# A change to a kernel

A Trainium2 kernel in raw Bass. Each change is traced through the code before it is run; then its result is given, and at the end why.

## The reference

~~~python
import numpy as np
import jax
import jax.numpy as jnp
def _softmax(x, axis=-1):
    return jax.nn.softmax(x, axis=axis)
def _gelu(x):
    return jax.nn.gelu(x, approximate=True)
def _silu(x):
    return jax.nn.silu(x)
def _sigmoid(x):
    return jax.nn.sigmoid(x)
def _layernorm(x, axis=-1, eps=1e-05):
    m = jnp.mean(x, axis=axis, keepdims=True)
    v = jnp.var(x, axis=axis, keepdims=True)
    return (x - m) / jnp.sqrt(v + eps)
def _scatter_add(tgt, idx, src, axis=0):
    return tgt.at[idx].add(src)
def _segment_sum(src, seg, n):
    return jax.ops.segment_sum(src, seg, n)
kernel_name = 'mk_adj_resnorm_d1_adj_r2_c253b2'
def setup_inputs(seed: int=0):
    np.random.seed(seed)
    _w = jnp.asarray
    def _rec_inputs():
        import jax
        import jax.numpy as jnp
        _gk = jax.random.key(seed)
        x = -0.0005207 + 1.001 * jax.random.normal(jax.random.fold_in(_gk, 1), (8192, 128), jnp.float32)
        _w = (1.0 + jnp.arange(8192, dtype=jnp.float32)) ** (-0.5)
        _w = _w / _w.mean()
        _pij = jnp.clip(0.00195312 * _w[:, None] * _w[None, :], 0.0, 1.0)
        _a = jax.random.uniform(jax.random.fold_in(_gk, 2), (8192, 8192)) < _pij
        adj = _a.astype(jnp.int32)
        return (x, adj)
    x, adj = _rec_inputs()
    def _L0_gnn_setup():
        import jax, jax.numpy as jnp
        import numpy as np
        ALPHA = 0.2
        MASK_VAL = -9000000000000000.0
        key = jax.random.key(seed)
        k1, k2, k3, k4 = jax.random.split(key, 4)
        N, Fin, Fout = (4096, 128, 128)
        h = jax.random.normal(k1, (N, Fin), dtype=jnp.float32)
        adj = jax.random.randint(k2, (N, N), 0, 2, dtype=jnp.int32)
        W = jax.random.normal(k3, (Fin, Fout), dtype=jnp.float32) * 0.06
        a = jax.random.normal(k4, (2 * Fout, 1), dtype=jnp.float32) * 0.06
        return {'h': h, 'adj': adj, 'W': W, 'a': a}
    _L0_gnn_all = _L0_gnn_setup()
    _L0_gnn_in = {k: v for k, v in _L0_gnn_all.items() if k in ('W', 'a')}
    del _L0_gnn_all
    return {'x': x, 'adj': adj, 'L0_gnn_W': _L0_gnn_in['W'], 'L0_gnn_a': _L0_gnn_in['a']}
def reference(x, adj, L0_gnn_W, L0_gnn_a):
    import jax
    import jax.numpy as jnp
    def _L0_gnn_ref(h, adj, W, a):
        import jax, jax.numpy as jnp
        import numpy as np
        ALPHA = 0.2
        MASK_VAL = -9000000000000000.0
        Fout = W.shape[1]
        Wh = h @ W
        a1, a2 = (a[:Fout, 0], a[Fout:, 0])
        e = (Wh @ a1)[:, None] + (Wh @ a2)[None, :]
        e = jnp.where(e > 0, e, ALPHA * e)
        e = jnp.where(adj > 0, e, MASK_VAL)
        attention = jax.nn.softmax(e, axis=1)
        h_prime = attention @ Wh
        return jax.nn.elu(h_prime)
    x = _layernorm(x + _L0_gnn_ref(x, adj, L0_gnn_W, L0_gnn_a), axis=-1)
    return x
_drawn_inputs = setup_inputs
def setup_inputs(seed=0):
    import zlib
    import numpy as np
    out = dict(_drawn_inputs(seed))
    spreads = {}
    factors = {}
    for name, (base, spread) in spreads.items():
        noise = np.random.default_rng([zlib.crc32(name.encode()), seed]).standard_normal(out[name].shape)
        drawn = base * np.exp(spread * noise) if base else spread * noise
        out[name] = jnp.asarray(drawn.astype(out[name].dtype))
    for name, factor in factors.items():
        out[name] = (out[name] * factor).astype(out[name].dtype)
    return out
~~~

## The kernel

This version passes the check below. Parts that the changes do not touch are left out, as marked.

~~~python
from contextlib import ExitStack
import concourse.bass as bass
from concourse import mybir
ALU = mybir.AluOpType
ACT = mybir.ActivationFunctionType
F32 = mybir.dt.float32
F16 = mybir.dt.float16
I32 = mybir.dt.int32
U8 = mybir.dt.uint8
F8 = mybir.dt.float8e4
AX = mybir.AxisListType
RMAX = bass.bass_isa.ReduceOp.max
P = 128
LEAK = 0.2
LN_EPS = 1e-5
TINY = 1e-30
V_TOP = 16384.0
MASKED = -9e15
NARROW = 8.0
def gat_kernel(nc, x, adj, W, a, out):
    N, D = x.shape
    assert D == P and N % 512 == 0
    RB = 4
    GROUP = RB * P
    NG = N // GROUP
    NC = N // P
    UC = 2
    SC = 4
    SLABS = NC // SC
    RING = 4
    MB = 4
    KB = 2
    TB = 4
    SIDE_BITS = (0x01010101, 0x02020202)
    STEEP = 1e30
    IB = 4
    PB = 4
    AHEAD = 2
    C1 = D + 1
    CW = D + 2
    XR = 4
    VQ = NC // SC
    SLAB = SC * GROUP
    with ExitStack() as ctx:
        def sb(name, shape, dt):
            return ctx.enter_context(nc.sbuf_tensor(name, shape, dt))
        def ps(name, shape, dt):
            return ctx.enter_context(nc.psum_tensor(name, shape, dt))
        def sem(name):
            return ctx.enter_context(nc.semaphore(name))
# ... lines 51 to 58 left out
        V = values[:, :].rearrange("p (c k w) -> p c k w", k=4, w=C1)
# ... lines 60 to 62 left out
        alpha = sb("alpha", [P, NC], F32)
        beta = sb("beta", [P, NC], F32)
        ident = sb("ident", [P, P], F32)
        wh_max = sb("wh_max", [P, 1], F32)
        mean_wh = sb("mean_wh", [P, D], F32)
# ... lines 68 to 99 left out
        T_MAX, WH_MAX, T_MIN_NEG, T_NEG, T_NEG_LEAK, WH_INV, TO_TOP, TO_MEAN, RANGE, NARROW_F = (
# ... lines 101 to 106 left out
        def pos_words(g, k):
            return (words if g else first_words)[:, k * W4:(k + 1) * W4]
        def neg_words(g, k):
            return pos_words(g, PB + k)
        def sides(words_of):
            return words_of.rearrange("p (c q w) -> p q c w", c=SC, q=2)
        neg_part, mix = (scratch[:, k * RB * C1:(k + 1) * RB * C1].rearrange("p (r w) -> p r w", w=C1)
                         for k in range(2))
        wide = scratch[:, 2 * RB * C1:]
        x_res, fill, h, hneg, hpos, y_out = (
            wide[:, k * GROUP:(k + 1) * GROUP].rearrange("p (r d) -> p r d", d=D) for k in range(6))
        rest_part = sb("rest_part", [P, RB, C1], F32)
        empty = sb("empty", [P, RB], F32)
        den = sb("den", [P, RB], F32)
        rden = sb("rden", [P, RB], F32)
        rscale = sb("rscale", [P, RB], F32)
        bn = sb("bn", [P, RB, 6], F32)
        mv = sb("mv", [P, RB, 2], F32)
        numbers = sb("numbers", [P, 3], F32)
        veps = sb("veps", [P, RB], F32)
        rstd = sb("rstd", [P, RB], F32)
# ... lines 128 to 130 left out
        acc = [ps(f"acc{r}", [P, 512], F32) for r in range(RB)]
# ... lines 132 to 138 left out
        x_res_landed = sem("x_res_landed")
        out_stored = sem("out_stored")
# ... lines 141 to 171 left out
        neg_ready = sem("neg_ready")
# ... lines 173 to 182 left out
        sums_done = sem("sums_done")
        part_ready = sem("part_ready")
        mix_ready = sem("mix_ready")
        total_ready = sem("total_ready")
        den_ready = sem("den_ready")
        inverse_ready = sem("inverse_ready")
        h_ready = sem("h_ready")
        elu_parts = sem("elu_parts")
        res_ready = sem("res_ready")
        bn_done = sem("bn_done")
        rstd_ready = sem("rstd_ready")
        last_step = sem("last_step")
        mv_ready = sem("mv_ready")
        y_ready = sem("y_ready")
        pool_step = sem("pool_step")
        adj_pairs = adj.rearrange("(q p h) m -> p q h m", p=P, h=2)
        adj_rows = adj.rearrange("(r p) m -> p r m", p=P)
        x_rows = x.rearrange("(r p) d -> p r d", p=P)
        out_rows = out.rearrange("(r p) d -> p r d", p=P)
        def path_of(eng):
            eng.wait_ge(narrow_ready, 1)
            return eng.value_load(narrow[0:1, 0:1], min_val=0, max_val=1)
        block = ctx.enter_context(nc.Block())
        @block.sync
        def _(sp):
            def load_x(b, k, first):
                if not first:
                    sp.wait_ge(xt_ready, b * XR + k - XR + 1)
                sp.dma_start(x_nat[k], x_rows[:, bass.ds((b * XR + k) * RB, RB), :]).then_inc(x_landed[k], 16)
            for k in range(XR):
                load_x(0, k, True)
            with sp.Fori(1, NG // XR) as b:
                for k in range(XR):
                    load_x(b, k, False)
            def load_slab(g, m, k, first):
                if not first:
                    sp.wait_ge(mask_ready, g * SLABS + m - RING + 1)
                for q in range(2):
                    sp.dma_start(slab[k][:, q, :, :],
                                 adj_pairs[:, 2 * g + q, :, bass.ds(m * (SC * P), SC * P)]
                                 ).then_inc(slab_landed[k], 16)
            for k in range(RING):
                load_slab(0, k, k, True)
            with sp.If(path_of(sp) == 1):
                with sp.Fori(1, SLABS // RING) as b:
                    for k in range(RING):
                        load_slab(0, b * RING + k, k, False)
                with sp.Fori(1, NG) as g:
                    with sp.Fori(0, SLABS // RING) as b:
                        for k in range(RING):
                            load_slab(g, b * RING + k, k, False)
            with sp.Else():
                for k in range(RING):
                    sp.wait_ge(slab_landed[k], 32)
                sp.wait_ge(mask_ready, AHEAD)
                sp.dma_start(adj_row, adj_rows[:, 0, :]).then_inc(row_landed, 16)
                with sp.Fori(1, NC) as i:
                    sp.wait_ge(scores_ready, i)
                    sp.dma_start(adj_row, adj_rows[:, bass.ds(i, 1), :]).then_inc(row_landed, 16)
            sp.wait_ge(out_stored, 16 * (NG + 1))
        @block.gpsimd
        def _(pool):
            nc.gpsimd.memset(ones[:, :], 1.0).then_inc(pool_step, 1)
            nc.gpsimd.memset(ident[:, :], 0.0).then_inc(pool_step, 1)
            pool.wait_ge(pool_step, 2)
            nc.gpsimd.affine_select(out=ident[:, :], in_=ident[:, :], compare_op=ALU.not_equal, fill=1.0,
                                    base=0, pattern=[[-1, P]], channel_multiplier=1).then_inc(consts_ready, 1)
            pool.wait_ge(consts_ready, 1)
            nc.gpsimd.tensor_copy(ident_h[:, :], ident[:, :]).then_inc(consts_ready, 1)
            for k, value in enumerate((-1.0, LN_EPS, -0.5)):
                ins = nc.gpsimd.memset(numbers[:, k:k + 1], value)
            ins.then_inc(consts_ready, 1)
            pool.wait_ge(pmax_in, 3)
            nc.gpsimd.partition_all_reduce(stat[:, 3:6], stat[:, 0:3], P, RMAX).then_inc(pmax_out, 1)
            pool.wait_ge(qs_ready, 2)
            def high_values(m):
                cs = slice(m * SC, (m + 1) * SC)
                nc.gpsimd.tensor_tensor(V[:, cs, 2, :], wh[:, cs, 0:C1],
                                        q2[:, cs].unsqueeze(2).broadcast_to([P, SC, C1]), ALU.mult
                                        ).then_inc(high_pool, 1)
            for m in range(VQ):
                high_values(m)
            def rows(m):
                return m.unsqueeze(2).broadcast_to([P, RB, D])
            def number(k, shape):
                ap = numbers[:, k:k + 1]
                return ap.unsqueeze(2).broadcast_to(shape) if len(shape) == 3 else ap.broadcast_to(shape)
            tt = nc.gpsimd.tensor_tensor
            full, few = [P, RB, D], [P, RB]
            STEPS = 7
            def epilogue(g):
                base = 2 + g * STEPS
                n = [0]
                def chain(ins):
                    ins.then_inc(pool_step, 1)
                    n[0] += 1
                    pool.wait_ge(pool_step, base + n[0])
                pool.wait_ge(inverse_ready, 2 * g + 2)
                chain(tt(fill[:, :, :], mean_wh[:, :].unsqueeze(1).broadcast_to(full), rows(empty[:, :]), ALU.mult))
                chain(tt(fill[:, :, :], fill[:, :, :], mix[:, :, 0:D], ALU.add))
                chain(tt(rscale[:, :], rden[:, :], wh_max[:, 0:1].broadcast_to(few), ALU.mult))
                tt(h[:, :, :], fill[:, :, :], rows(rscale[:, :]), ALU.mult).then_inc(h_ready, 1)
                pool.wait_ge(elu_parts, 3 * g + 3)
                chain(tt(h[:, :, :], hneg[:, :, :], number(0, full), ALU.add))
                chain(tt(h[:, :, :], h[:, :, :], hpos[:, :, :], ALU.add))
                pool.wait_ge(x_res_landed, 16 * (g + 1))
                tt(h[:, :, :], h[:, :, :], x_res[:, :, :], ALU.add).then_inc(res_ready, 1)
                pool.wait_ge(mv_ready, g + 1)
                chain(tt(veps[:, :], mv[:, :, 1], number(1, few), ALU.add))
                tt(rstd[:, :], veps[:, :], number(2, few), ALU.pow)
                if type(g) is not int or g > 0:
                    pool.wait_ge(out_stored, 16 * g)
                chain(tt(y_out[:, :, :], h[:, :, :], rows(mv[:, :, 0]), ALU.subtract))
                tt(y_out[:, :, :], y_out[:, :, :], rows(rstd[:, :]), ALU.mult).then_inc(y_ready, 1)
                assert n[0] == STEPS, n[0]
            epilogue(0)
            with pool.Fori(1, NG - 1) as g:
                epilogue(g)
            pool.wait_ge(mv_ready, NG)
            tt(veps[:, :], mv[:, :, 1], number(1, few), ALU.add).then_inc(pool_step, 1)
            pool.wait_ge(pool_step, 2 + (NG - 1) * STEPS + 1)
            tt(rstd[:, :], veps[:, :], number(2, few), ALU.pow).then_inc(rstd_ready, 1)
        @block.scalar
        def _(act):
            act.dma_start(w_in[:, 0:D], W).then_inc(w_in_landed, 16)
            act.dma_start(a_in[:, :], a.rearrange("(k p) o -> p (k o)", p=P),
                          allow_slow_non_contiguous=True).then_inc(w_in_landed, 16)
            def turn_x(g, k):
                act.wait_ge(xt_ready, g + 1)
                if not (type(g) is int and g < 2):
                    act.wait_ge(wh_ready, g - 1)
                nc.scalar.copy(x_t[k][:, :], p_xt[k]).then_inc(xt_copied, 1)
            def keep_wh(g, k):
                act.wait_ge(wh_ready, g + 1)
                if not (type(g) is int and g < 2):
                    act.wait_ge(srow_ready, g - 1)
                half = p_wh[k][1].rearrange("p (c w) -> p c w", w=CW)
                nc.scalar.copy(s_cols[k][:, 2:4], half[:, :, D + 1]).then_inc(s_cols_act, 1)
                nc.scalar.copy(wh[:, bass.ds(g * RB + 2, 2), :], half).then_inc(wh_act, 1)
            def keep_s(g, k):
                act.wait_ge(srow_ready, g + 1)
                nc.scalar.copy(s_row[:, bass.ds(g * GROUP, GROUP)], p_srow[k]).then_inc(srow_copied, 1)
# ... lines 325 to 339 left out
            def normalize(n, m, first):
                act.wait_ge(slab_landed[m % RING], 32 * (n // RING + 1))
                if not first:
                    act.wait_ge(pack_ready, n - MB + 1)
                nc.scalar.activation(mask[m % MB], slab[m % RING], ACT.Sign).then_inc(mask_ready, 1)
            for m in range(AHEAD):
                normalize(m, m, True)
            act.wait_ge(bias_ready, 2)
            nc.scalar.activation(q1[:, :], neg_t[:, :], ACT.Exp, bias=stat[:, T_NEG], scale=-1.0).then_inc(q_ready, 1)
            nc.scalar.activation(q2[:, :], neg_t[:, :], ACT.Exp, bias=stat[:, T_NEG_LEAK], scale=-LEAK).then_inc(q_ready, 1)
            def factors():
                act.wait_ge(z_ready, 2)
                nc.scalar.activation(alpha[:, :], zmin[:, :], ACT.Exp).then_inc(q_ready, 1)
                nc.scalar.activation(beta[:, :], zmax[:, :], ACT.Exp, scale=-1.0).then_inc(q_ready, 1)
            def high_values(m):
                if m == 0:
                    act.wait_ge(qs_ready, 2)
                for c in range(m * SC, (m + 1) * SC):
                    ins = nc.scalar.activation(V[:, c, 0, :], wh[:, c, 0:C1], ACT.Copy, scale=q1[:, c:c + 1])
                ins.then_inc(high_act, 1)
            def compare(g, m, n):
                if n >= IB:
                    act.wait_ge(pos_ready, 2 * (n - IB + 1))
                for c in range(SC // 2, SC):
                    ins = nc.scalar.activation(above[m % IB][:, c * GROUP:(c + 1) * GROUP],
                                               s_row[:, g * GROUP:(g + 1) * GROUP], ACT.Relu,
                                               bias=steep_t[:, m * SC + c:m * SC + c + 1], scale=STEEP)
                ins.then_inc(above_act, 1)
            act.wait_ge(srow_copied, NG)
            act.wait_ge(xt_ready, NG)
            act.wait_ge(steep_ready, 1)
            def evacuate(g):
                if type(g) is not int or g > 0:
                    act.wait_ge(total_ready, g)
                for r in range(RB):
                    if r < RB - 1:
                        act.wait_ge(sums_done, (RB - 1) * g + r + 1)
                    else:
                        act.wait_ge(slab_used, SLABS * g + SLABS)
                    for part, k, factor in ((neg_part, 2, beta), (rest_part, 1, alpha)):
                        nc.scalar.activation(part[:, r, :], acc[r][:, k * C1:(k + 1) * C1], ACT.Copy,
                                             scale=factor[:, bass.ds(g * RB + r, 1)]).then_inc(part_ready, 1)
            def elu(g):
                act.wait_ge(h_ready, g + 1)
                nc.scalar.activation(hpos[:, :, :], h[:, :, :], ACT.Relu).then_inc(elu_parts, 1)
                nc.scalar.activation(hneg[:, :, :], h[:, :, :], ACT.Relu, scale=-1.0).then_inc(elu_parts, 1)
                act.wait_ge(elu_parts, 3 * g + 2)
                nc.scalar.activation(hneg[:, :, :], hneg[:, :, :], ACT.Exp, scale=-1.0).then_inc(elu_parts, 1)
            def store(g):
                act.wait_ge(y_ready, g + 1)
                act.dma_start(out_rows[:, bass.ds(g * RB, RB), :], y_out[:, :, :]).then_inc(out_stored, 16)
            def load_res(g):
                if type(g) is not int or g > 0:
                    act.wait_ge(res_ready, g)
                act.dma_start(x_res[:, :, :], x_rows[:, bass.ds(g * RB, RB), :]).then_inc(x_res_landed, 16)
            def group(g, first):
                for m in range(SLABS):
                    if first:
                        high_values(m)
                        if m == 0:
                            factors()
                    if m == 4 and not first:
                        evacuate(g - 1)
                        load_res(g - 1)
                    if m == 9 and not first:
                        elu(g - 1)
                    if m == 15 and not first:
                        store(g - 1)
                    compare(g, m, g * SLABS + m)
                    n = g * SLABS + m + AHEAD
                    if n < NG * SLABS:
                        normalize(n, n % SLABS, n < MB)
            def general_rows(i):
                act.wait_ge(scores_ready, i + 1)
                nc.scalar.activation(score, score, ACT.Exp, bias=neg_max[:, 0:1]).then_inc(probs_ready, 1)
            def general_group(g):
                load_res(g)
                for r in range(RB):
                    general_rows(g * RB + r)
                elu(g)
                store(g)
            def last_group(g):
                for r in range(RB):
                    act.wait_ge(last_step, 2 * RB + r + 1)
                    nc.scalar.activation(hneg[:, r, :], hneg[:, r, :], ACT.Exp).then_inc(elu_parts, 1)
                for r in range(0, RB, 2):
                    act.wait_ge(y_ready, g + r + 2)
                    act.dma_start(out_rows[:, g * RB + r:g * RB + r + 2, :], y_out[:, r:r + 2, :]).then_inc(out_stored, 16)
            with act.If(path_of(act) == 1):
                group(0, True)
                for g in range(1, NG):
                    group(g, False)
                evacuate(NG - 1)
            with act.Else():
                act.wait_ge(high_pool, VQ)
                general_group(0)
                with act.Fori(1, NG - 1) as g:
                    general_group(g)
                for r in range(RB):
                    general_rows((NG - 1) * RB + r)
            load_res(NG - 1)
            last_group(NG - 1)
        @block.vector
        def _(dve):
            chained = [0]
            def link(ins):
                ins.then_inc(dve_step, 1)
                chained[0] += 1
                dve.wait_ge(dve_step, chained[0])
            dve.wait_ge(wt_ready, 1)
            nc.vector.tensor_copy(w_t[:, :], p_wh[0][0][:, 0:D]).then_inc(wt_copied, 1)
            dve.wait_ge(wt_ready, 2)
            nc.vector.tensor_copy(w_in[:, D:D + 1], p_srow[0][:, 1:2]).then_inc(wt_copied, 1)
            nc.vector.tensor_copy(w_in[:, D + 1:CW], p_srow[0][:, 0:1]).then_inc(wt_copied, 1)
            def keep_wh(g, k):
                dve.wait_ge(wh_ready, g + 1)
                if not (type(g) is int and g < 2):
                    dve.wait_ge(srow_ready, g - 1)
                half = p_wh[k][0].rearrange("p (c w) -> p c w", w=CW)
                nc.vector.tensor_copy(s_cols[k][:, 0:2], half[:, :, D + 1]).then_inc(s_cols_dve, 1)
                nc.vector.tensor_copy(wh[:, bass.ds(g * RB, 2), :], half).then_inc(wh_dve, 1)
            def largest_wh(g):
                dve.wait_ge(wh_dve, g + 1)
                dve.wait_ge(wh_act, g + 1)
                nc.vector.tensor_reduce(gmax[:, bass.ds(g, 1)], wh[:, bass.ds(g * RB, RB), 0:D], AX.XY, ALU.max,
                                        apply_absolute_value=True).then_inc(gmax_ready, 1)
            keep_wh(0, 0)
            keep_wh(1, 1)
# ... lines 468 to 472 left out
            largest_wh(NG - 1)
            nc.vector.tensor_reduce(stat[:, 0:1], wh[:, :, D], AX.X, ALU.max).then_inc(pmax_in, 1)
            nc.vector.tensor_reduce(stat[:, 2:3], wh[:, :, D], AX.X, ALU.min, negate=True).then_inc(pmax_in, 1)
            dve.wait_ge(gmax_ready, NG)
            nc.vector.tensor_reduce(stat[:, 1:2], gmax[:, :], AX.X, ALU.max).then_inc(pmax_in, 1)
            nc.vector.tensor_scalar(steep_t[:, :], wh[:, :, D], STEEP, None, ALU.mult).then_inc(steep_ready, 1)
            link(nc.vector.tensor_scalar(neg_t[:, :], wh[:, :, D], -1.0, None, ALU.mult))
            dve.wait_ge(pmax_out, 1)
            nc.vector.tensor_scalar(stat[:, T_NEG], stat[:, T_MAX], -1.0, None, ALU.mult).then_inc(bias_ready, 1)
            nc.vector.tensor_scalar(stat[:, T_NEG_LEAK], stat[:, T_MAX], -LEAK, None, ALU.mult).then_inc(bias_ready, 1)
            link(nc.vector.tensor_scalar(wh_max[:, :], stat[:, WH_MAX], TINY, None, ALU.max))
            link(nc.vector.reciprocal(stat[:, WH_INV], wh_max[:, :]))
            link(nc.vector.tensor_scalar(stat[:, TO_TOP], stat[:, WH_INV], V_TOP, None, ALU.mult))
            link(nc.vector.tensor_scalar(wh[:, :, D], wh[:, :, D], 0.0, wh_max[:, 0:1], ALU.mult, ALU.add))
            dve.wait_ge(q_ready, 2)
            nc.vector.tensor_scalar(q1[:, :], q1[:, :], stat[:, TO_TOP], None, ALU.mult).then_inc(qs_ready, 1)
            nc.vector.tensor_scalar(q2[:, :], q2[:, :], stat[:, TO_TOP], None, ALU.mult).then_inc(qs_ready, 1)
            dve.wait_ge(qs_ready, 2)
            def low_values(m):
# ... lines 492 to 498 left out
            def take_mean():
                dve.wait_ge(wt_ready, 3)
                nc.vector.tensor_scalar(mean_wh[:, :], p_mean, stat[:, TO_MEAN], None, ALU.mult).then_inc(mean_taken, 1)
            nc.vector.tensor_tensor(stat[:, RANGE], stat[:, T_MAX], stat[:, T_MIN_NEG], ALU.add).then_inc(dve_step, 1)
            nc.vector.tensor_scalar(z08[:, :], wh[:, :, D + 1], stat[:, T_MAX], 1.0 - LEAK, ALU.add,
                                    ALU.mult).then_inc(dve_step, 1)
            chained[0] += 2
            dve.wait_ge(dve_step, chained[0])
            nc.vector.tensor_scalar(stat[:, NARROW_F], stat[:, RANGE], NARROW, None, ALU.is_le).then_inc(dve_step, 1)
            nc.vector.tensor_scalar(zmin[:, :], z08[:, :], 0.0, None, ALU.min).then_inc(z_ready, 1)
            nc.vector.tensor_scalar(zmax[:, :], z08[:, :], 0.0, None, ALU.max).then_inc(z_ready, 1)
            nc.vector.tensor_scalar(stat[:, TO_MEAN], stat[:, WH_INV], 1.0 / N, None, ALU.mult).then_inc(dve_step, 1)
            chained[0] += 2
            dve.wait_ge(dve_step, chained[0])
# ... lines 513 to 515 left out
            def pack(n, m, first):
                dve.wait_ge(mask_ready, n + 1)
                if not first:
                    dve.wait_ge(psT_ready, n - KB + 1)
                low, high = mask_ints[m % MB][:, 0, :], mask_ints[m % MB][:, 1, :]
                nc.vector.scalar_tensor_tensor(packed[m % KB][:, :], high, 1, low, ALU.logical_shift_left,
                                               ALU.bitwise_or).then_inc(pack_ready, 1)
            def compare(g, c0, m):
                for c in range(SC // 2):
                    ins = nc.vector.tensor_scalar(above[m % IB][:, c * GROUP:(c + 1) * GROUP],
                                                  s_row[:, bass.ds(g * GROUP, GROUP)],
                                                  neg_t[:, c0 + c:c0 + c + 1], 255.0, ALU.is_gt, ALU.mult)
                ins.then_inc(above_dve, 1)
# ... lines 529 to 538 left out
            def rest(g, n, m):
                for q in range(2):
                    dve.wait_ge(pos_ready, 2 * n + q + 1)
                    ins = nc.vector.scalar_tensor_tensor(sides(neg_words(g, m % PB))[:, q], turned_words[m % TB],
                                                         SIDE_BITS[q], sides(pos_words(g, m % PB))[:, q],
                                                         ALU.bitwise_and, ALU.bitwise_xor)
                ins.then_inc(neg_ready, 1)
            def combine(g, blocks=range(RB)):
                for r in blocks:
                    dve.wait_ge(part_ready, 2 * (RB * g + r) + 2)
                    nc.vector.scalar_tensor_tensor(mix[:, r, :], acc[r][:, 0:C1], alpha[:, bass.ds(g * RB + r, 1)],
                                                   neg_part[:, r, :], ALU.mult, ALU.add).then_inc(mix_ready, 1)
            def total(g):
                dve.wait_ge(mix_ready, RB * g + RB)
                nc.vector.tensor_tensor(mix[:, :, :], mix[:, :, :], rest_part[:, :, :], ALU.add).then_inc(total_ready, 1)
                dve.wait_ge(total_ready, g + 1)
            def invert(g):
                dve.wait_ge(mix_ready, RB * g + RB)
                nc.vector.tensor_scalar(empty[:, :], mix[:, :, D], 0.0, None, ALU.is_equal).then_inc(inverse_ready, 1)
                nc.vector.scalar_tensor_tensor(den[:, :], mix[:, :, D], 0.0, mix[:, :, D], ALU.is_equal,
                                               ALU.add).then_inc(den_ready, 1)
                dve.wait_ge(den_ready, g + 1)
                nc.vector.reciprocal(rden[:, :], den[:, :]).then_inc(inverse_ready, 1)
            def statistics(g):
                dve.wait_ge(res_ready, g + 1)
                for r in range(RB):
                    nc.vector.bn_stats(bn[:, r, :], h[:, r, :]).then_inc(bn_done, 1)
            def aggregate():
                for r in range(RB):
                    ins = nc.vector.bn_aggr(mv[:, r, :], bn[:, r, :])
                ins.then_inc(mv_ready, 1)
            def group(g, first, last=False):
                for m in range(SLABS):
                    n = g * SLABS + m
                    if m == 2 and not first:
                        combine(g - 1)
                    if m == 11 and not first:
                        dve.wait_ge(bn_done, RB * g)
                    if first:
                        low_values(m)
                    split(int(not first), n, m, first and m < PB)
                    if m + 1 < SLABS:
                        compare(g, (m + 1) * SC, m + 1)
                    elif not last:
                        compare(g + 1, 0, 0)
                    if not (last and m + AHEAD >= SLABS):
                        pack(n + AHEAD, (m + AHEAD) % SLABS, False)
                    rest(int(not first), n, m)
                    if first and m == 0:
                        take_mean()
                    if not first:
                        if m == 2:
                            total(g - 1)
                        if m == 3:
                            invert(g - 1)
                        if m == 10:
                            statistics(g - 1)
                        if m == 11:
                            aggregate()
            def general_turns(i, first, out_of):
                with dve.Fori(0, NC // RB) as q:
                    dve.wait_ge(turn_ready, i * (NC // RB) + q + 1)
                    out_of(q).then_inc(turn_copied, 1)
            def general_rows(i):
                step = 3 * i
                dve.wait_ge(row_landed, 16 * (i + 1))
                nc.vector.tensor_scalar(cap, adj_row, 0.0, -0.5, ALU.is_gt, ALU.add)
                nc.vector.tensor_scalar(leaky[:, :], t_row, wh[:, bass.ds(i, 1), D + 1], None,
                                        ALU.add).then_inc(score_step, 1)
                dve.wait_ge(score_step, step + 1)
                nc.vector.scalar_tensor_tensor(leaky[:, :], leaky[:, :], LEAK, leaky[:, :], ALU.mult,
                                               ALU.max).then_inc(score_step, 1)
                dve.wait_ge(score_step, step + 2)
                nc.vector.scalar_tensor_tensor(score, cap, -2.0 * MASKED, leaky[:, :], ALU.mult,
                                               ALU.min).then_inc(score_step, 1)
                dve.wait_ge(score_step, step + 3)
                nc.vector.tensor_reduce(neg_max[:, :], score, AX.X, ALU.max, negate=True).then_inc(scores_ready, 1)
                general_turns(i + 1, False, lambda q: nc.vector.tensor_copy(x_t[0][:, :], p_xt[0]))
            def general_sums(g):
                for r in range(RB):
                    i = g * RB + r
                    general_rows(i)
                    dve.wait_ge(sums_ready, i + 1)
                    nc.vector.tensor_copy(mix[:, r, :], acc[0][:, 0:C1]).then_inc(mix_ready, 1)
            def general_group(g):
                general_sums(g)
                invert(g)
                statistics(g)
                dve.wait_ge(bn_done, RB * g + RB)
                nc.vector.tensor_copy(spare[:, :], neg_max[:, :])
                aggregate()
            def last_group(g):
                invert(g)
                dve.wait_ge(inverse_ready, 2 * g + 2)
                link(nc.vector.tensor_scalar(rscale[:, :], rden[:, :], wh_max[:, 0:1], None, ALU.mult))
                dve.wait_ge(res_ready, g)
                for r in range(RB):
                    nc.vector.scalar_tensor_tensor(fill[:, r, :], mean_wh[:, :], empty[:, r:r + 1], mix[:, r, 0:D],
                                                   ALU.mult, ALU.add).then_inc(last_step, 1)
                for r in range(RB):
                    dve.wait_ge(last_step, r + 1)
                    dve.wait_ge(y_ready, g)
                    nc.vector.tensor_scalar(h[:, r, :], fill[:, r, :], rscale[:, r:r + 1], None,
                                            ALU.mult).then_inc(last_step, 1)
                for r in range(RB):
                    dve.wait_ge(last_step, RB + r + 1)
                    nc.vector.tensor_scalar(hneg[:, r, :], h[:, r, :], 0.0, None, ALU.min).then_inc(last_step, 1)
                for r in range(RB):
                    dve.wait_ge(elu_parts, 3 * g + r + 1)
                    nc.vector.scalar_tensor_tensor(hpos[:, r, :], hneg[:, r, :], -1.0, h[:, r, :],
                                                   ALU.add, ALU.max).then_inc(last_step, 1)
                dve.wait_ge(x_res_landed, 16 * (g + 1))
                for r in range(RB):
                    dve.wait_ge(last_step, 3 * RB + r + 1)
                    nc.vector.tensor_tensor(h[:, r, :], hpos[:, r, :], x_res[:, r, :], ALU.add).then_inc(last_step, 1)
                for r in range(RB):
                    dve.wait_ge(last_step, 4 * RB + r + 1)
                    nc.vector.bn_stats(bn[:, r, :], h[:, r, :]).then_inc(bn_done, 1)
                dve.wait_ge(bn_done, RB * g + RB)
                aggregate()
                dve.wait_ge(rstd_ready, 1)
                dve.wait_ge(out_stored, 16 * g)
                for r in range(RB):
                    nc.vector.tensor_scalar(y_out[:, r, :], h[:, r, :], mv[:, r, 0:1], rstd[:, r:r + 1],
                                            ALU.subtract, ALU.mult).then_inc(y_ready, 1)
            for m in range(AHEAD):
                pack(m, m, True)
            compare(0, 0, 0)
            path = path_of(dve)
            with dve.If(path == 1):
                group(0, True)
                with dve.Fori(1, NG - 1) as g:
                    group(g, False)
                group(NG - 1, False, True)
                combine(NG - 1)
                total(NG - 1)
            with dve.Else():
                dve.wait_ge(high_pool, VQ)
                take_mean()
                nc.vector.memset(wh[:, :, D], 1.0).then_inc(ones_col, 1)
                nc.vector.memset(wh_max[:, :], 1.0).then_inc(ones_col, 1)
                general_turns(0, True, lambda q: nc.vector.tensor_scalar(
                    t_row[:, bass.ds(q * GROUP, GROUP)], p_xt[0], -1.0, None, ALU.mult))
                dve.wait_ge(turn_copied, NC // RB)
                general_group(0)
                with dve.Fori(1, NG - 1) as g:
                    general_group(g)
                general_sums(NG - 1)
            last_group(NG - 1)
        @block.tensor
        def _(pe):
            mm = nc.tensor.matmul
            pe.wait_ge(w_in_landed, 32)
            pe.wait_ge(consts_ready, 3)
            def turn_x(b, i):
                g, k = b * XR + i, i % 2
                pe.wait_ge(x_landed[i], 16 * (b + 1))
                if not (type(g) is int and g < 2):
                    pe.wait_ge(xt_copied, g - 1)
                for r in range(RB):
                    ins = nc.tensor.transpose(p_xt[k][:, r * P:(r + 1) * P], x_nat[i][:, r, :], ident[:, :])
                ins.then_inc(xt_ready, 1)
# ... lines 701 to 722 left out
            pe.wait_ge(wt_copied, 1)
            mm(p_srow[0][:, 0:2], w_t[:, :], a_in[:, :], start=True, stop=True).then_inc(wt_ready, 1)
            turn_x(0, 1)
            pe.wait_ge(wt_copied, 3)
# ... lines 727 to 742 left out
            pe.wait_ge(xt_copied, NG)
            def sum_values(chunks):
                for c in chunks:
                    ins = mm(p_mean, ones[:, :], wh[:, c, 0:D], start=(c == 0), stop=(c == NC - 1))
                if chunks[-1] == NC - 1:
                    ins.then_inc(wt_ready, 1)
            def transposes(m, chunks=range(SC)):
                for c in chunks:
                    ins = nc.tensor.transpose(turned[m % TB][:, c, :], packed_words[m % KB][:, c * P:(c + 1) * P],
                                              ident_h[:, :])
                if chunks[-1] == SC - 1:
                    ins.then_inc(psT_ready, 1)
            def products(g, m, taken, turns=None):
                pos, neg = (pick(g, m % PB).bitcast(F8) for pick in (pos_words, neg_words))
                by_chunk = [(c, r) for c in range(UC) for r in range(RB)]
                by_block = [(c, r) for r in range(RB) for c in range(UC)]
                for half in range(0, SC, UC):
                    begins = m == 0 and half == 0
                    ends = m == SLABS - 1 and half == SC - UC
                    for c, r in by_block if begins or ends else by_chunk:
                        start, stop = begins and c == 0, ends and c == UC - 1
                        if start and taken is not None:
                            pe.wait_ge(mix_ready, taken + r)
                            transposes(turns, range(r * SC // RB, (r + 1) * SC // RB))
                        at = ((half + c) * RB + r) * P
                        values_of = V[:, m * SC + half + c, :, :]
                        mm(acc[r][:, 0:2 * C1], pos[:, at:at + P], values_of[:, 0:2, :],
                           start=start, stop=False, skip_group_check=True)
                        for k in (2, 3):
                            ins = mm(acc[r][:, 2 * C1:3 * C1], neg[:, at:at + P], values_of[:, k, :],
                                     start=False, stop=stop and k == 3, skip_group_check=True)
                        if stop and r < RB - 1:
                            ins.then_inc(sums_done, 1)
                ins.then_inc(slab_used, 1)
            def step(n, m, first, taken):
                if n == 3:
                    pe.wait_ge(mean_taken, 1)
                if n < SLABS + AHEAD:
                    pe.wait_ge(low_parts, n - AHEAD + 1)
                pe.wait_ge(pack_ready, n + 1)
                pe.wait_ge(neg_ready, n - AHEAD + 1)
                if m == AHEAD and not first:
                    products((n - AHEAD) // SLABS, 0, taken, m)
                else:
                    transposes(m)
                    products((n - AHEAD) // SLABS, (m - AHEAD) % SLABS, None)
            QUADS = NC // RB
            def general_t():
                for q in range(QUADS):
                    if q:
                        pe.wait_ge(turn_copied, q)
                    for k in range(RB):
                        c = q * RB + k
                        ins = nc.tensor.transpose(p_xt[0][:, k * P:(k + 1) * P],
                                                  neg_t[:, c:c + 1].broadcast_to([P, P]), ident[:, :])
                    ins.then_inc(turn_ready, 1)
            def general_rows(i):
                pe.wait_ge(probs_ready, i + 1)
                for q in range(QUADS):
                    pe.wait_ge(turn_copied, (i + 1) * QUADS + q)
                    for k in range(RB):
                        c = q * RB + k
                        ins = nc.tensor.transpose(p_xt[0][:, k * P:(k + 1) * P], score[:, c * P:(c + 1) * P],
                                                  ident[:, :])
                    ins.then_inc(turn_ready, 1)
                    pe.wait_ge(turn_copied, (i + 1) * QUADS + q + 1)
                    if q == 0 and not (type(i) is int and i == 0):
                        pe.wait_ge(mix_ready, i)
                    for k in range(RB):
                        c = q * RB + k
                        ins = mm(acc[0][:, 0:C1], x_t[0][:, k * P:(k + 1) * P], wh[:, c, 0:C1],
                                 start=(c == 0), stop=(c == NC - 1))
                ins.then_inc(sums_ready, 1)
            sum_values(range(NC // 2))
            for m in range(AHEAD):
                pe.wait_ge(pack_ready, m + 1)
                transposes(m)
            sum_values(range(NC // 2, NC))
            path = path_of(pe)
            with pe.If(path == 1):
                for m in range(AHEAD, SLABS):
                    step(m, m, True, None)
                for g in range(1, NG):
                    for m in range(SLABS):
                        step(g * SLABS + m, m, False, RB * g - RB + 1)
                for m in range(AHEAD):
                    pe.wait_ge(neg_ready, NG * SLABS - AHEAD + m + 1)
                    products(NG - 1, SLABS - AHEAD + m, None)
            with pe.Else():
                pe.wait_ge(ones_col, 2)
                general_t()
                general_rows(0)
                with pe.Fori(1, NC) as i:
                    general_rows(i)
_INS = ["x", "adj", "L0_gnn_W", "L0_gnn_a"]
def kernel(**inputs):
    import numpy as _np
    import concourse.bacc as _bacc
    from concourse import mybir as _mybir
    from concourse.bass_utils import run_bass_kernel_spmd as _run
    nc = _bacc.Bacc("TRN2", target_bir_lowering=False, num_devices=1)
    arrays, args = {}, []
    for name in _INS:
        a = _np.ascontiguousarray(inputs[name])
        arrays[f"in_{name}_dram"] = a
        args.append(nc.dram_tensor(f"in_{name}_dram", a.shape, _mybir.dt.from_np(a.dtype), kind="ExternalInput").ap())
    shape = inputs["x"].shape
    args.append(nc.dram_tensor("out_0_dram", shape, _mybir.dt.float32, kind="ExternalOutput").ap())
# ... lines 851 to 854 left out
~~~

## The check

Each version is built for the chip and then run in the instruction-level simulator with its race detector on. The run must end, and the outputs must be finite and agree with the reference within bounds. A version can fail by a data race, a semaphore race, a deadlock, NaN or inf, wrong values, a read of memory that it has not written, or a refusal by the build. The simulator fills memory that was never written with NaN and refuses most reads of bytes that still belong to an earlier tile. The race detector takes semaphore waits and drains, with what follows from them, as order. Queue order serves between TensorE's matmuls and transposes, except in the row-tile case below; on another engine it does not order a compute instruction's write after an earlier compute instruction's read, whatever the distance. It also counts as data races, when nothing orders them, two engines on one PSUM bank and 32-partition quadrant, reads included; two matmuls from different row tiles of one tiling mode into one bank and quadrant; and two Pool instructions in which different Q7 cores both read or both write the same 16 partitions, the cores being counted from each operand's start partition. A wait on an engine's compute instruction covers its earlier compute instructions. Most reads of SBUF or PSUM bytes last written under another tensor's name are refused, padding included.

## Change 1, to the kernel above

~~~diff
--- before.py
+++ after.py
@@ -192,6 +192,10 @@
         bn_done = sem("bn_done")
         rstd_ready = sem("rstd_ready")
         last_step = sem("last_step")
+        tail_step = sem("tail_step")
+        tail_h = sem("tail_h")
+        tail_exp = sem("tail_exp")
+        tail_mv = sem("tail_mv")
         mv_ready = sem("mv_ready")
         y_ready = sem("y_ready")
         pool_step = sem("pool_step")
@@ -239,7 +243,13 @@
                 with sp.Fori(1, NC) as i:
                     sp.wait_ge(scores_ready, i)
                     sp.dma_start(adj_row, adj_rows[:, bass.ds(i, 1), :]).then_inc(row_landed, 16)
-            sp.wait_ge(out_stored, 16 * (NG + 1))
+            with sp.If(path_of(sp) == 1):
+                for r in range(RB):
+                    sp.wait_ge(y_ready, NG + r)
+                    sp.dma_start(out_rows[:, (NG - 1) * RB + r, :], y_out[:, r, :]).then_inc(out_stored, 16)
+                sp.wait_ge(out_stored, 16 * (NG - 1 + RB))
+            with sp.Else():
+                sp.wait_ge(out_stored, 16 * (NG + 1))
         @block.gpsimd
         def _(pool):
             nc.gpsimd.memset(ones[:, :], 1.0).then_inc(pool_step, 1)
@@ -298,10 +308,19 @@
             epilogue(0)
             with pool.Fori(1, NG - 1) as g:
                 epilogue(g)
-            pool.wait_ge(mv_ready, NG)
-            tt(veps[:, :], mv[:, :, 1], number(1, few), ALU.add).then_inc(pool_step, 1)
-            pool.wait_ge(pool_step, 2 + (NG - 1) * STEPS + 1)
-            tt(rstd[:, :], veps[:, :], number(2, few), ALU.pow).then_inc(rstd_ready, 1)
+            done = 2 + (NG - 1) * STEPS
+            with pool.If(path_of(pool) == 1):
+                for r in range(RB):
+                    one = slice(r, r + 1)
+                    pool.wait_ge(tail_mv, r + 1)
+                    tt(veps[:, one], mv[:, r, 1:2], numbers[:, 1:2], ALU.add).then_inc(pool_step, 1)
+                    pool.wait_ge(pool_step, done + r + 1)
+                    tt(rstd[:, one], veps[:, one], numbers[:, 2:3], ALU.pow).then_inc(rstd_ready, 1)
+            with pool.Else():
+                pool.wait_ge(mv_ready, NG)
+                tt(veps[:, :], mv[:, :, 1], number(1, few), ALU.add).then_inc(pool_step, 1)
+                pool.wait_ge(pool_step, done + 1)
+                tt(rstd[:, :], veps[:, :], number(2, few), ALU.pow).then_inc(rstd_ready, 1)
         @block.scalar
         def _(act):
             act.dma_start(w_in[:, 0:D], W).then_inc(w_in_landed, 16)
@@ -418,6 +437,17 @@
                     general_rows(g * RB + r)
                 elu(g)
                 store(g)
+            def lower_sums(r):
+                act.wait_ge(sums_done, (RB - 1) * (NG - 1) + r + 1)
+                i = (NG - 1) * RB + r
+                for part, k, factor in ((neg_part, 2, beta), (rest_part, 1, alpha)):
+                    nc.scalar.activation(part[:, r, :], acc[r][:, k * C1:(k + 1) * C1], ACT.Copy,
+                                         scale=factor[:, i:i + 1]).then_inc(part_ready, 1)
+            def lower_exp(r):
+                act.wait_ge(tail_h, r + 1)
+                nc.scalar.activation(hneg[:, r, :], h[:, r, :], ACT.Relu, scale=-1.0).then_inc(tail_exp, 1)
+                act.wait_ge(tail_exp, 2 * r + 1)
+                nc.scalar.activation(hneg[:, r, :], hneg[:, r, :], ACT.Exp, scale=-1.0).then_inc(tail_exp, 1)
             def last_group(g):
                 for r in range(RB):
                     act.wait_ge(last_step, 2 * RB + r + 1)
@@ -429,7 +459,13 @@
                 group(0, True)
                 for g in range(1, NG):
                     group(g, False)
-                evacuate(NG - 1)
+                load_res(NG - 1)
+                act.wait_ge(total_ready, NG - 1)
+                for r in range(RB):
+                    lower_sums(r)
+                    if r:
+                        lower_exp(r - 1)
+                lower_exp(RB - 1)
             with act.Else():
                 act.wait_ge(high_pool, VQ)
                 general_group(0)
@@ -437,8 +473,8 @@
                     general_group(g)
                 for r in range(RB):
                     general_rows((NG - 1) * RB + r)
-            load_res(NG - 1)
-            last_group(NG - 1)
+                load_res(NG - 1)
+                last_group(NG - 1)
         @block.vector
         def _(dve):
             chained = [0]
@@ -627,6 +663,63 @@
                 dve.wait_ge(bn_done, RB * g + RB)
                 nc.vector.tensor_copy(spare[:, :], neg_max[:, :])
                 aggregate()
+            tail = [0]
+            def mark(ins):
+                ins.then_inc(tail_step, 1)
+                tail[0] += 1
+                return tail[0]
+            def finish(r, b, e):
+                ahead, behind = r < RB, 0 <= b < RB
+                if ahead:
+                    i = (NG - 1) * RB + r
+                    weight, one = mix[:, r, D:C1], slice(r, r + 1)
+                    dve.wait_ge(part_ready, 2 * (RB * (NG - 1) + r) + 2)
+                    upper = mark(nc.vector.scalar_tensor_tensor(mix[:, r, :], acc[r][:, 0:C1], alpha[:, i:i + 1],
+                                                                neg_part[:, r, :], ALU.mult, ALU.add))
+                if behind:
+                    dve.wait_ge(tail_exp, 2 * b + 2)
+                    raised = mark(nc.vector.scalar_tensor_tensor(hpos[:, b, :], hneg[:, b, :], -1.0, h[:, b, :],
+                                                                 ALU.add, ALU.max))
+                if ahead:
+                    dve.wait_ge(tail_step, upper)
+                    mixed = mark(nc.vector.tensor_tensor(mix[:, r, :], mix[:, r, :], rest_part[:, r, :], ALU.add))
+                if behind:
+                    dve.wait_ge(tail_step, raised)
+                    if b == 0:
+                        dve.wait_ge(x_res_landed, 16 * NG)
+                    joined = mark(nc.vector.tensor_tensor(hpos[:, b, :], hpos[:, b, :], x_res[:, b, :], ALU.add))
+                if ahead:
+                    dve.wait_ge(tail_step, mixed)
+                    if r == 0:
+                        dve.wait_ge(res_ready, NG - 1)
+                    nc.vector.tensor_scalar(empty[:, one], weight, 0.0, None, ALU.is_equal).then_inc(inverse_ready, 1)
+                    full = mark(nc.vector.scalar_tensor_tensor(den[:, one], weight, 0.0, weight, ALU.is_equal, ALU.add))
+                if behind:
+                    dve.wait_ge(tail_step, joined)
+                    if b == 0:
+                        dve.wait_ge(y_ready, NG - 1)
+                    counted = mark(nc.vector.bn_stats(bn[:, b, :], hpos[:, b, :]))
+                if ahead:
+                    dve.wait_ge(tail_step, full)
+                    turned_over = mark(nc.vector.reciprocal(rden[:, one], den[:, one]))
+                    dve.wait_ge(inverse_ready, 2 * (NG - 1) + r + 1)
+                    filled = mark(nc.vector.scalar_tensor_tensor(fill[:, r, :], mean_wh[:, :], empty[:, one],
+                                                                 mix[:, r, 0:D], ALU.mult, ALU.add))
+                if behind:
+                    dve.wait_ge(tail_step, counted)
+                    nc.vector.bn_aggr(mv[:, b, :], bn[:, b, :]).then_inc(tail_mv, 1)
+                if ahead:
+                    dve.wait_ge(tail_step, turned_over)
+                    scaled = mark(nc.vector.tensor_scalar(rscale[:, one], rden[:, one], wh_max[:, 0:1], None, ALU.mult))
+                if ahead:
+                    dve.wait_ge(tail_step, max(scaled, filled))
+                    nc.vector.tensor_scalar(h[:, r, :], fill[:, r, :], rscale[:, one], None, ALU.mult).then_inc(tail_h, 1)
+                if e >= 0:
+                    dve.wait_ge(rstd_ready, e + 1)
+                    if e == 0:
+                        dve.wait_ge(out_stored, 16 * (NG - 1))
+                    nc.vector.tensor_scalar(y_out[:, e, :], hpos[:, e, :], mv[:, e, 0:1], rstd[:, e:e + 1],
+                                            ALU.subtract, ALU.mult).then_inc(y_ready, 1)
             def last_group(g):
                 invert(g)
                 dve.wait_ge(inverse_ready, 2 * g + 2)
@@ -670,8 +763,8 @@
                 with dve.Fori(1, NG - 1) as g:
                     group(g, False)
                 group(NG - 1, False, True)
-                combine(NG - 1)
-                total(NG - 1)
+                for r in range(RB + 2):
+                    finish(r, r - 1, r - 2)
             with dve.Else():
                 dve.wait_ge(high_pool, VQ)
                 take_mean()
@@ -684,7 +777,7 @@
                 with dve.Fori(1, NG - 1) as g:
                     general_group(g)
                 general_sums(NG - 1)
-            last_group(NG - 1)
+                last_group(NG - 1)
         @block.tensor
         def _(pe):
             mm = nc.tensor.matmul
@@ -752,6 +845,23 @@
                                               ident_h[:, :])
                 if chunks[-1] == SC - 1:
                     ins.then_inc(psT_ready, 1)
+            def one_block(m, pos, neg, c, r, start, stop):
+                at = (c * RB + r) * P
+                values_of = V[:, m * SC + c, :, :]
+                mm(acc[r][:, 0:2 * C1], pos[:, at:at + P], values_of[:, 0:2, :],
+                   start=start, stop=False, skip_group_check=True)
+                for k in (2, 3):
+                    ins = mm(acc[r][:, 2 * C1:3 * C1], neg[:, at:at + P], values_of[:, k, :],
+                             start=False, stop=stop and k == 3, skip_group_check=True)
+                return ins
+            def last_products(g):
+                pe.wait_ge(neg_ready, NG * SLABS)
+                for r in range(RB):
+                    for m in range(SLABS - AHEAD, SLABS):
+                        pos, neg = (pick(g, m % PB).bitcast(F8) for pick in (pos_words, neg_words))
+                        for c in range(SC):
+                            ins = one_block(m, pos, neg, c, r, False, m == SLABS - 1 and c == SC - 1)
+                    ins.then_inc(sums_done, 1)
             def products(g, m, taken, turns=None):
                 pos, neg = (pick(g, m % PB).bitcast(F8) for pick in (pos_words, neg_words))
                 by_chunk = [(c, r) for c in range(UC) for r in range(RB)]
@@ -764,13 +874,7 @@
                         if start and taken is not None:
                             pe.wait_ge(mix_ready, taken + r)
                             transposes(turns, range(r * SC // RB, (r + 1) * SC // RB))
-                        at = ((half + c) * RB + r) * P
-                        values_of = V[:, m * SC + half + c, :, :]
-                        mm(acc[r][:, 0:2 * C1], pos[:, at:at + P], values_of[:, 0:2, :],
-                           start=start, stop=False, skip_group_check=True)
-                        for k in (2, 3):
-                            ins = mm(acc[r][:, 2 * C1:3 * C1], neg[:, at:at + P], values_of[:, k, :],
-                                     start=False, stop=stop and k == 3, skip_group_check=True)
+                        ins = one_block(m, pos, neg, half + c, r, start, stop)
                         if stop and r < RB - 1:
                             ins.then_inc(sums_done, 1)
                 ins.then_inc(slab_used, 1)
@@ -825,9 +929,7 @@
                 for g in range(1, NG):
                     for m in range(SLABS):
                         step(g * SLABS + m, m, False, RB * g - RB + 1)
-                for m in range(AHEAD):
-                    pe.wait_ge(neg_ready, NG * SLABS - AHEAD + m + 1)
-                    products(NG - 1, SLABS - AHEAD + m, None)
+                last_products(NG - 1)
             with pe.Else():
                 pe.wait_ge(ones_col, 2)
                 general_t()
~~~

### Trace

1. Hunks in order.
- Four semaphores: `tail_step`, `tail_h`, `tail_exp`, `tail_mv`.
- SP: on the narrow path, four single-block stores of `y_out` gated by `y_ready`, and a new final count on `out_stored`.
- Pool: the final `veps`/`rstd` pair is split per block on the narrow path; the old form moves to Else.
- ACT: `lower_sums`, `lower_exp`; `evacuate(NG - 1)` goes, and `load_res`/`last_group` move per path.
- DVE: `finish(r, b, e)` replaces `combine`, `total`, `last_group` on the narrow path.
- PE: `one_block` is factored out; `last_products` replaces the last two `products`, with `sums_done` and without `slab_used`.

Sizes: N = 8192, NC = 64, NG = 16, SLABS = 16, RB = 4.

2. SP and `out_stored`. On the narrow path ACT's `store(g - 1)` at `m == 15` runs for groups 0 to 14: 15 stores, 240. SP adds four: 304. `16 * (NG - 1 + RB)` = 16·19 = 304. Else: general groups 0 to 14 store 15 times and `last_group` twice, 272 = `16 * (NG + 1)`. Can SP's increments satisfy an earlier wait for an ACT store? SP's first store waits `y_ready` 16. Pool supplies 15 (epilogues 0 to 14) and DVE the sixteenth, which follows `dve.wait_ge(out_stored, 16 * (NG - 1))`. So the 240 is complete before SP issues anything, and only the full total is awaited afterwards. The Trainium skill's DMA page warns that two DMAs in flight on one semaphore make intermediate counts meaningless; no intermediate count is read here.

3. `y_ready` per block: SP waits 16, 17, 18, 19; DVE increments after e = 0, 1, 2, 3. DVE's first follows its wait on `y_ready` 15 at b = 0, so the two producers do not mix.

4. Pool tail. After epilogue 14, `pool_step` is 2 + 15·7 = 107 = `done`. For r = 0 the wait is 108, for r = 3 it is 111; one increment each. Operands `veps[:, one]`, `mv[:, r, 1:2]`, `numbers[:, 1:2]` are all [P, 1], SBUF, starting at partition 0. Could the new `rstd[:, 0:1]` write overtake the last epilogue's read of `rstd`? Pool first waits `tail_mv` 1, whose `bn_aggr` follows `dve.wait_ge(y_ready, NG - 1)`, and that fifteenth increment sits on the multiply that reads `rstd`. `veps`: its old reader lies before a chained subtract, so it is covered. `path_of(pool)` waits `narrow_ready`; the lines that write `narrow` are left out, but the other engines use the same call.

5. PE counts. `products` runs for 254 slabs before `last_products`, covering slabs 14 and 15 of group 15 last. `sums_done`: 3 per group for groups 0 to 14 gives 45; `last_products` adds 46, 47, 48, 49. `lower_sums` waits 3·15 + r + 1 = 46 to 49. `neg_ready` 256 is reached because `rest` increments once for each of 256 slabs. Does anything now miss slab_used 255 and 256? The printed waiter, `evacuate`, asks at most 16·14 + 16 = 240. `split` is left out; any wait there for reuse of PB = 4 word buffers at slab 255 would need about 252, but that line is not visible.

6. PE arithmetic. `one_block` takes the chunk as `half + c`, so `at` and `V` index are as before. In `last_products` slabs 14 and 15 use word slots 2 and 3, different buffers. Every call has `start` False; the group was opened at m = 0 by the 2·C1 matmul per bank, and `stop` falls on m = 15, c = 3, k = 3. Only the order among the banks changes; within each bank the summation order is as before.

7. PSUM banks. `acc[r]` fills one bank each. PE finishes block r, then `sums_done`; ACT reads `acc[r]` twice; DVE's `upper` waits `part_ready` 120 + 2r + 2 (15 groups × 8 = 120), past both ACT reads. While ACT is on bank r, PE is on r + 1 or later. No pair meets.

8. ACT buffers. `load_res(15)` waits `res_ready` 15 before overwriting `x_res`; DVE waits `x_res_landed` 256 = 16·16. `total_ready` 15 comes from `total(14)`, ordered after `combine(14)` through `mix_ready`, so `neg_part` and `rest_part` are free.

9. Main suspicion: `finish(0, -1, -2)` writes `h[:, 0, :]` without waiting `y_ready` 15; that wait stands only at b == 0 in `finish(1, ...)`. Pool's epilogue 14 reads `h` in its subtract as late as just before that increment. `res_ready` 15 alone does not cover it. Follow `part_ready` 122 instead: its producer is ACT's `lower_sums(0)`, and earlier in ACT's stream group 15 ran `store(14)` at m = 15, with `act.wait_ge(y_ready, g + 1)` = 15. So Pool's epilogue 14 is complete before ACT can issue those activations, and DVE has waited for them. That closes `h`, and with it `fill`, `rscale`, `rden`, `empty`, `mix`, `hneg` and `hpos`.

10. DVE chain inside `finish`. At r = 0: `upper` = 1, wait 1; `mixed` = 2, wait 2; `empty` raises `inverse_ready` to 31, `full` = 3, wait 3; `turned_over` = 4; wait 31 = 2·15 + 0 + 1; `filled` = 5; wait 4; `scaled` = 6; wait 6; then `h`, `tail_h` = 1. Each reader follows a wait on its writer. At r = 2, b = 1, e = 0 the interleaving holds the same way: `raised` precedes `joined`, `joined` precedes `bn_stats`, `counted` precedes `bn_aggr`. `bn` reuse after group 14's `bn_aggr` goes through `mv_ready` 15, Pool, `y_ready` 15. The last step reads `mv[:, e]` and `rstd[:, e]` under `rstd_ready` e + 1, which descends from `tail_mv` e + 1. At r = 4 only b = 3, e = 2 are live; at r = 5 only e = 3.

11. Deadlock between ACT and DVE? ACT order: sums 0, sums 1, exp 0, sums 2, exp 1, sums 3, exp 2, exp 3. `finish(1)` needs sums 1 then exp 0; exp 0 needs `tail_h` 1 from `finish(0)`, which needs only sums 0. `finish(2)` needs sums 2, behind exp 0, already free. Pool needs `tail_mv` in order and returns `rstd_ready`; no cycle. `tail_exp`: ACT waits 2r + 1, DVE 2b + 2, single producer.

12. Values. `hneg` becomes Relu(-h), then exp(-hneg) = exp(min(h, 0)); `hpos` = max(that − 1, h), the ELU. `x_res` is added, `bn_stats` takes `hpos`, and `y_out` subtracts the mean from `hpos` and multiplies by `rstd`. `rscale` = `rden`·`wh_max`, as before. PE's highest `mix_ready` wait is 57 + 3 = 60, met by `combine(14)`; the tail leaves `mix_ready` alone harmlessly.

13. Else keeps `load_res`, `last_group`, Pool's `mv_ready` 16 and the old counts. `link` is used in Else only after the split, so its Python count stays consistent.

14. Weighing: no fault was met. The riskiest new access is DVE's write of `h[:, 0, :]` ahead of its own `y_ready` wait; it is closed by `act.wait_ge(y_ready, g + 1)` in `store(14)` before the `part_ready` that DVE awaits. The remaining doubt is `split` and other left-out lines. The forecast is a pass.

Verdict before the run: it passes the check (chance of passing: 88 in 100).

### Result

The version passed the check. It also gave the right result on a Trainium2 chip.

## Why change 1 passed

A near version failed with a data race:

~~~text
PsumBankConflict: PSUM bank conflict (core 0): Activation READ(acc0) and the earlier DVE READ(acc0) both use PSUM bank 4, partitions 0-31, and nothing orders them: the earlier instruction is DVE instruction #2233 and engine Activation is only synchronized with DVE instructions through #2232.
Prior Instruction I-3901 : DVE TensorCopy wait:S[sums_done]>=46 out=[dt.float32@rest_part_set:[[516, 128], [1, 129]]] in=[dt.float32@acc0_set+129:[[512, 128], [1, 129]]]  update:S[tail_step]++1
[cut]
~~~

From that version to this one:

~~~diff
--- before.py
+++ after.py
@@ -441,6 +441,7 @@
                 act.wait_ge(sums_done, (RB - 1) * (NG - 1) + r + 1)
                 i = (NG - 1) * RB + r
-                nc.scalar.activation(neg_part[:, r, :], acc[r][:, 2 * C1:3 * C1], ACT.Copy,
-                                     scale=beta[:, i:i + 1]).then_inc(part_ready, 1)
+                for part, k, factor in ((neg_part, 2, beta), (rest_part, 1, alpha)):
+                    nc.scalar.activation(part[:, r, :], acc[r][:, k * C1:(k + 1) * C1], ACT.Copy,
+                                         scale=factor[:, i:i + 1]).then_inc(part_ready, 1)
             def lower_exp(r):
                 act.wait_ge(tail_h, r + 1)
@@ -673,9 +674,7 @@
                     i = (NG - 1) * RB + r
                     weight, one = mix[:, r, D:C1], slice(r, r + 1)
-                    dve.wait_ge(sums_done, (RB - 1) * (NG - 1) + r + 1)
-                    summed = mark(nc.vector.tensor_copy(rest_part[:, r, :], acc[r][:, C1:2 * C1]))
-                    dve.wait_ge(tail_step, summed)
-                    summed = mark(nc.vector.tensor_tensor(rest_part[:, r, :], acc[r][:, 0:C1], rest_part[:, r, :],
-                                                          ALU.add))
+                    dve.wait_ge(part_ready, 2 * (RB * (NG - 1) + r) + 2)
+                    upper = mark(nc.vector.scalar_tensor_tensor(mix[:, r, :], acc[r][:, 0:C1], alpha[:, i:i + 1],
+                                                                neg_part[:, r, :], ALU.mult, ALU.add))
                 if behind:
                     dve.wait_ge(tail_exp, 2 * b + 2)
@@ -683,8 +682,6 @@
                                                                  ALU.add, ALU.max))
                 if ahead:
-                    dve.wait_ge(tail_step, summed)
-                    dve.wait_ge(part_ready, 2 * RB * (NG - 1) + r + 1)
-                    mixed = mark(nc.vector.scalar_tensor_tensor(mix[:, r, :], rest_part[:, r, :], alpha[:, i:i + 1],
-                                                                neg_part[:, r, :], ALU.mult, ALU.add))
+                    dve.wait_ge(tail_step, upper)
+                    mixed = mark(nc.vector.tensor_tensor(mix[:, r, :], mix[:, r, :], rest_part[:, r, :], ALU.add))
                 if behind:
                     dve.wait_ge(tail_step, raised)
~~~

The riskiest place is the tail's handover of each `acc[r]` bank from PE to ACT to DVE. `sums_done` tells two engines at once that a bank is complete, so it orders each after PE but not against each other. Here only ACT takes it, in `lower_sums`, and both its reads of `acc[r]` increment `part_ready`. DVE waits `2 * (RB * (NG - 1) + r) + 2`, which is 122, 124, 126, 128. Fifteen earlier groups give 120, so that value means both ACT reads of block r are done before `acc[r][:, 0:C1]` is read.

In the near version DVE also waited on `sums_done` (46 for r = 0) and copied `acc[r][:, C1:2 * C1]`, while ACT read the same bank under the same wait. The message names DVE TensorCopy I-3901 against an Activation read, bank 4, partitions 0-31; the ACT side is likely the `neg_part` activation, since its instruction is cut. This version moves that read to ACT (first hunk) and puts DVE behind `part_ready` (second hunk).

The deciding rule, two engines on one bank and quadrant, reads included, is in the check and the message; the Trainium skill's PSUM page reports ScalarE-read with VectorE-read colliding on trn2. The near version on a chip: not run.

The trace in hindsight. The forecast was right. Step 7 decided it: 120 + 2r + 2 recounts, and both ACT reads precede DVE's. Step 9 also holds: `store(14)` waits `y_ready` 15 before `lower_sums` can issue, which covers `h`. The counts 304, 272, 107, 49 and 60 recount.

Step 11 is false in "which needs only sums 0": `finish(0)` also waits `res_ready` 15. It does no harm, as ACT's `load_res(NG - 1)` waits for the same value before sums 0.

Step 5 left `split` open, and step 4 left the lines that write `narrow`; the pass settles both for this run in the simulator, and the chip gave the right result.

To carry over. When a tail is split per block and two engines read one PSUM bank, check that the second reader waits on the first reader's last read, not merely on the matmul that both await.
